# A change to a kernel

A Trainium2 kernel in raw Bass. Each change is traced through the code before it is run; then its result is given, and at the end why.

## The inputs

From the reference program:

~~~python
kernel_name = 'mk_flamingo_gated_d1_seqx_r4_d19e44'
~~~

The reference program's inputs, by name, type and shape:

~~~text
x: float32 [4, 512, 256]
ctx_768: float32 [4, 1024, 192]
g_xattn: float32 [1]
g_ffn: float32 [1]
L0_xattn_Wq: float32 [256, 256]
L0_xattn_bq: float32 [256]
L0_xattn_Wk: float32 [192, 256]
L0_xattn_bk: float32 [256]
L0_xattn_Wv: float32 [192, 256]
L0_xattn_bv: float32 [256]
L0_xattn_Wo: float32 [256, 256]
L0_xattn_bo: float32 [256]
L0_ffn_norm_weight: float32 [256]
L0_ffn_router_w: float32 [8, 256]
L0_ffn_sw1: float32 [256, 1024]
L0_ffn_sb1: float32 [1024]
L0_ffn_sw2: float32 [1024, 256]
L0_ffn_sb2: float32 [256]
L0_ffn_ew1: float32 [8, 256, 1024]
L0_ffn_eb1: float32 [8, 1024]
L0_ffn_ew2: float32 [8, 1024, 256]
L0_ffn_eb2: float32 [8, 256]
~~~

## The kernel

This version passes the check below. Parts that the changes do not touch are left out, as marked.

~~~python
from contextlib import ExitStack
import concourse.bass as bass
from concourse import mybir
ALU = mybir.AluOpType
ACT = mybir.ActivationFunctionType
# ... lines 6 to 11 stand in the diff
LN_EPS, RMS_EPS, TOP_EPS = 1e-5, 1e-8, 1e-6
Z_LOW, Z_HIGH = -88.7, 16.635533
CLAMP = 10000.0
LOGIT_SAFE, V_SAFE = 40.0, 1e24
def flamingo_block(nc, x, ctx_kv, g_xattn, g_ffn, wq, bq, wk, bk, wv, bv, wo, bo,
                   norm_w, router_w, sw1, sb1, sw2, sb2, ew1, eb1, ew2, eb2, out):
    B, NQ, D = x.shape
# ... lines 19 to 24 stand in the diff
    KT = NK // P
    KD = D // P
    CH = CK // 2
    HM = H // P
    GROUPS = HEADS // 4
    CHUNK = 2 * P
    SHARED = B * NQ // CHUNK
# ... lines 32 to 42 stand in the diff
    b1_cols = nc.dram_tensor("b1_cols", (E + 1, P, HM), F32).ap()
    with ExitStack() as top:
        def sem(name):
            return top.enter_context(nc.semaphore(name))
        def sb(name, shape, dt=F32, scope=top):
            return scope.enter_context(nc.sbuf_tensor(name, shape, dt))
        x_sb = sb("x_sb", [P, T, D])
        normed = sb("normed", [P, T, D])
        ident = sb("ident", [P, P])
# ... lines 52 to 57 stand in the diff
        logits = sb("logits", [P, T, E])
        rw_t = sb("rw_t", [P, KD, E])
        iota_e = sb("iota_e", [P, E])
        iota_s = sb("iota_s", [P, SLOTS])
# ... lines 62 to 67 left out
        half_neg = sb("half_neg", [P, QT])
        flag = sb("flag", [1, 1], I32)
        one = ExitStack()
        k_stack = sb("k_stack", [P, HEADS // 2, NK], F32R, one)
        q_stack = sb("q_stack", [P, HEADS // 2, 2, NQ], F32R, one)
# ... lines 73 to 106 stand in the diff
        on = [sb(f"on{i}", [P, HEADS, DH], F32, one) for i in range(2)]
        on_p = [[sb(f"on_p{i}{j}", [P, KD, P], F32R, one) for j in range(2)] for i in range(2)]
        r_sum = sb("r_sum", [P, HEADS], F32, one)
# ... lines 110 to 152 left out
        pv = [top.enter_context(nc.psum_tensor(f"pv{i}", [P, 512], F32)) for i in range(2)]
# ... lines 154 to 162 stand in the diff
        dve_step = sem("dve_step")
# ... lines 164 to 167 left out
        normed_done = sem("normed_done")
# ... lines 169 to 175 stand in the diff
        post_done = sem("post_done")
        post_read = sem("post_read")
        slow_stack = sem("slow_stack")
# ... lines 179 to 183 left out
        slow_max_in = [sem(f"slow_max_in{i}") for i in range(2)]
# ... lines 185 to 191 stand in the diff
        pv_done = sem("pv_done")
        pv_read = sem("pv_read")
        b1_read = sem("b1_read")
        b1_out = sem("b1_out")
# ... lines 196 to 205 left out
        w1_hi = sem("w1_hi")
# ... lines 207 to 218 left out
        gathered = [sem(f"gathered{i}") for i in range(4)]
# ... lines 220 to 298 stand in the diff
                pair = 0
                for n in range(B):
                    for g in range(GROUPS):
                        if n >= 1:
                            sp.wait_ge(slow_scores, 2 * KT * ((n - 1) * GROUPS + g + 1))
# ... lines 304 to 367 left out
            for t in range(T):
                sp.wait_ge(combined, t + 1)
                sp.dma_start(out_t[t], x_sb[:, t, :]).then_inc(stored, 16)
            sp.wait_ge(stored, 16 * T)
        @block.gpsimd
        def _(pool):
            count = [0]
            def step(ins):
# ... lines 376 to 422 stand in the diff
                step(nc.gpsimd.tensor_tensor(rt[:, :], rs[:, which, :], rs[:, which, :], ALU.mult))
                step(nc.gpsimd.tensor_tensor(rt[:, :], rt[:, :], ra[:, :], ALU.mult))
                step(nc.gpsimd.tensor_scalar(rt[:, :], rt[:, :], -0.5, 1.5, ALU.mult, ALU.add))
                nc.gpsimd.tensor_tensor(rs[:, which, :], rs[:, which, :], rt[:, :],
                                        ALU.mult).then_inc(rstd_done, 1)
                pool.wait_ge(rstd_done, rstd_at(which))
# ... lines 429 to 432 left out
            def norm_x(n):
                pool.wait_ge(stats_done, rstds[0] + 1)
                rsqrt(0, mv[:, 0, :, 1], 1.0, LN_EPS)
            def norm_mlp(n):
                pool.wait_ge(stats_done, rstds[0] + 1)
# ... lines 438 to 460 stand in the diff
                for pair in range(B * GROUPS * 2):
                    pool.wait_ge(slow_high, pair + 1)
                    both = high[pair % 2][:, :, :].rearrange("p a n -> p (a n)")
# ... lines 464 to 471 left out
            def w2_low(s):
# ... lines 473 to 475 left out
                nc.gpsimd.tensor_tensor(w2_p[s % 2][1][:, :, :], w2_raw[s % 2][:, :, :],
# ... lines 477 to 483 stand in the diff
                                            in_=normed[:, t, :], in_offset=None).then_inc(scattered, 16)
            for s in range(1, SLOTS + 1):
                w2_low(s)
            pool.wait_ge(y_out[0], 16 * ((SLOTS + 1) // 2))
            pool.wait_ge(y_out[1], 16 * (SLOTS // 2))
            for t in range(T):
                if t >= 4:
                    pool.wait_ge(combined, t - 3)
                for c in range(2):
                    pool.indirect_dma_start(out=y_in[t % 4][c][:, :], out_offset=None, in_=slot_y,
                                            in_offset=bass.IndirectOffsetOnAxis(ap=dest[:, c, t:t + 1], axis=0)
# ... lines 495 to 530 stand in the diff
# ... lines 531 to 533 left out
                    if ready is scores_done:
                        nc.scalar.activation(prob[w % 2][u % 2][:, :, :], sc[u % 2][:, :, :], ACT.Exp,
                                             scale=SCALE).then_inc(exp_done, 1)
# ... lines 537 to 587 left out
        def _(dve):
            v = nc.vector
            count = [0]
            def step(ins):
                count[0] += 1
                ins.then_inc(dve_step, 1)
                return count[0]
            def settle():
                dve.wait_ge(dve_step, count[0])
# ... lines 597 to 600 left out
            fill = [0]
# ... lines 602 to 612 left out
            def ln_x_stats(n):
                dve.wait_ge(loaded_x[n], 16)
                for t in range(QT):
                    last = stats(0, n * QT + t, t)
                    if t < QT - 1:
                        step(last)
                last.then_inc(stats_done, 1)
# ... lines 620 to 672 stand in the diff
                dve.wait_ge(checks_sum, 1)
                v.tensor_reduce(checks[0:1, 0:1], mb[0][0:1, 0:2], AX.X, ALU.add).then_inc(checks_done, 1)
# ... lines 675 to 682 stand in the diff
                bank = filled()
                tile = n * QT + t
                if kind == T1:
# ... lines 686 to 694 stand in the diff
                elif kind == T3:
                    step(v.tensor_tensor(stage_t[:, :], bank[:, 0:D], bo_bc[:, :], ALU.add))
                    settle()
                    v.scalar_tensor_tensor(x_sb[:, tile, :], stage_t[:, :], tanh_g[:, 0:1],
                                           x_sb[:, tile, :], ALU.mult, ALU.add).then_inc(post_read, 1)
                    dve.wait_ge(post_read, fill[0])
# ... lines 701 to 725 left out
            def rms_mlp(n):
                dve.wait_ge(rstd_done, stat_rounds[0])
                for t in range(QT):
                    last = v.scalar_tensor_tensor(normed[:, n * QT + t, :], normed[:, n * QT + t, :],
                                                  rs[:, 2, t:t + 1], nw_bc[:, :], ALU.mult, ALU.mult)
# ... lines 731 to 759 stand in the diff
                at = b * GROUPS + g
                dve.wait_ge(pv_done, (at + 1) * KT)
                v.tensor_copy(o_t[:, g, :], pv[at % 2][:, :]).then_inc(pv_read, 1)
# ... lines 763 to 975 left out
        def _(pe):
            mm = nc.tensor.matmul
# ... lines 978 to 982 left out
            fill = [0]
            def bank():
                fill[0] += 1
# ... lines 986 to 1018 stand in the diff
                    for u in range(2):
                        kt = 2 * j + u
                        last = product(dst[:, u * D:(u + 1) * D],
# ... lines 1022 to 1030 stand in the diff
                dst = bank()
                if kind == T1:
                    pe.wait_ge(pv_read, GROUPS * (n + 1))
                    for g in range(GROUPS):
                        last = nc.tensor.transpose(dst[:, g * P:(g + 1) * P], o_t[:, g, t * P:(t + 1) * P], ident[:, :])
                elif kind == T2:
                    pe.wait_ge(post_read, after(n, T1, t))
# ... lines 1038 to 1043 left out
                elif kind == T4:
                    pe.wait_ge(normed_done, n + 1)
                    for u in range(2):
                        for k in range(KD):
                            at = (u * KD + k) * P
# ... lines 1049 to 1060 left out
            def slow_at(b, g, i, kt):
                pair = (b * GROUPS + g) * 2 + i
                return 1 + pair * (1 + 5 * KT - 1) + 1 + 5 * (kt - 1) + 1
# ... lines 1064 to 1070 stand in the diff
                        pe.wait_ge(exp_done, u - 1)
# ... lines 1072 to 1074 left out
            def values(w):
# ... lines 1076 to 1080 left out
                for j in range(4):
# ... lines 1082 to 1089 stand in the diff
                last = nc.tensor.transpose(pv[1][:, k * E:(k + 1) * E], rw_rows[:, k * P:(k + 1) * P], ident[0:E, 0:E])
# ... lines 1091 to 1099 stand in the diff
# ... lines 1100 to 1108 left out
            def general_attention():
                u = 0
# ... lines 1111 to 1119 stand in the diff
                                    pe.wait_ge(slow_step, slow_at(b, g, i, kt))
                                elif i or g or b:
                                    pe.wait_ge(slow_high, (b * GROUPS + g) * 2 + i)
# ... lines 1123 to 1129 stand in the diff
                        scores(b * WS + s)
# ... lines 1131 to 1217 left out
~~~

## The check

Each version is built for the chip and then run in the instruction-level simulator with its race detector on. The run must end, and the outputs must be finite and agree with the reference within bounds. A version can fail by a data race, a semaphore race, a deadlock, NaN or inf, wrong values, a read of memory that it has not written, or a refusal by the build. The simulator fills memory that was never written with NaN and refuses most reads of bytes that still belong to an earlier tile.

## Change 1, to the kernel above

~~~diff
--- before.py
+++ after.py
@@ -6,6 +6,7 @@
 AX = mybir.AxisListType
 F32 = mybir.dt.float32
 F32R = mybir.dt.float32r
+BF16 = mybir.dt.bfloat16
 I32 = mybir.dt.int32
 U32 = mybir.dt.uint32
 P = 128
@@ -19,6 +20,7 @@
     _, NK, CK = ctx_kv.shape
     E, _, H = ew1.shape
     HEADS, DH = 16, 16
+    PH = P // DH
     SCALE = float(DH) ** -0.5
     QT = NQ // P
     T = B * QT
@@ -32,11 +34,12 @@
     SLOTS = (2 * B * NQ - E) // CHUNK + E
     CHUNKS = SHARED + SLOTS
     PASSES = ((0, 0), (0, 1), (1, 0))
+    DEEP = 4
     x_t = x.rearrange("b (t p) d -> b p t d", p=P)
     ctx_t = ctx_kv.rearrange("b (t p) c -> b p t c", p=P)
     out_t = out.rearrange("b (t p) d -> (b t) p d", p=P)
-    k_rows = nc.dram_tensor("k_rows", (B, 2, D, NK), F32).ap()
-    q_rows = nc.dram_tensor("q_rows", (B, 2, D, NQ), F32).ap()
+    k_rows = nc.dram_tensor("k_rows", (B, HEADS // 2, P, NK), F32).ap()
+    q_rows = nc.dram_tensor("q_rows", (B, HEADS // 2, P, NQ), F32).ap()
     slot_x = nc.dram_tensor("slot_x", (SLOTS * CHUNK, D), F32).ap()
     slot_y = nc.dram_tensor("slot_y", (SLOTS * CHUNK, D), F32).ap()
     maxima = nc.dram_tensor("maxima", (B, HEADS // 2, P, 2 * NQ), F32).ap()
@@ -52,6 +55,7 @@
         before = sb("before", [P, P])
         ones = sb("ones", [P, P])
         bo_bc = sb("bo_bc", [P, D])
+        bv_bc = sb("bv_bc", [P, D])
         nw_bc = sb("nw_bc", [P, D])
         tanh_g = sb("tanh_g", [P, 2])
         g_bc = sb("g_bc", [P, 2])
@@ -73,34 +77,31 @@
         v_sb = [sb(f"v{n}", [P, KT, HEADS, DH + 1], F32, one) for n in range(B)]
         wo_p = [sb(f"wo_p{i}", [P, KD, D], F32R, one) for i in range(2)]
         qkv = ExitStack()
-        ctx_raw = [sb(f"ctx_raw{i}", [P, KT, CK], F32, qkv) for i in range(2)]
+        ctx_raw = sb("ctx_raw", [P, KT, CK], F32, qkv)
         ctx_p = [sb(f"ctx_p{i}", [CH, 2, NK], F32R, qkv) for i in range(2)]
         xn_p = [sb(f"xn_p{i}", [P, KD, NQ], F32R, qkv) for i in range(2)]
         wq_p = [sb(f"wq_p{i}", [P, KD, D], F32R, qkv) for i in range(2)]
         wk_p = [sb(f"wk_p{i}", [CH, 2, D], F32R, qkv) for i in range(2)]
         wv_p = [sb(f"wv_p{i}", [CH, 2, D], F32R, qkv) for i in range(2)]
-        bv_bc = sb("bv_bc", [P, D], F32, qkv)
         qk_col = sb("qk_col", [P, 2 * KD], F32, qkv)
         bq_col, bk_col = qk_col[:, 0:KD], qk_col[:, KD:2 * KD]
-        head_of = sb("head_of", [P, P], F32R, qkv)
-        junk = sb("junk", [P, 512], F32, qkv)
+        head_of = sb("head_of", [P, HEADS + PH], F32R, qkv)
+        junk = sb("junk", [P, 512], BF16, qkv)
         v_ss = sb("v_ss", [P, B, KT // 2], F32, qkv)
-        norm2 = sb("norm2", [8, B, 6], I32, qkv)
-        k_max = sb("k_max", [8, B, KD], F32, qkv)
-        qk_max = sb("qk_max", [8, B, KD], F32, qkv)
+        norm2 = sb("norm2", [HEADS, B, 3], I32, qkv)
+        k_max = sb("k_max", [HEADS, B], F32, qkv)
+        qk_max = sb("qk_max", [HEADS, B], F32, qkv)
         checks = sb("checks", [P, 2], F32, qkv)
         v_ok = sb("v_ok", [P, B, KT // 2], F32, qkv)
-        zero = normed[:, T - 2:T, :]
         raw = ExitStack()
         w_raw = sb("w_raw", [P, 4, 512], F32, raw)
         bias_rows = sb("bias_rows", [P, P], F32, raw)
         b1_all = sb("b1_all", [P, E + 1, HM], F32, raw)
         rw_rows = sb("rw_rows", [E, D], F32, raw)
-        head_f = sb("head_f", [P, P], F32, raw)
+        head_f = sb("head_f", [P, HEADS + PH], F32, raw)
         raw.close()
-        stage_f = [sb(f"stage_f{i}", [P, 512], F32, qkv) for i in range(2)]
-        stage_s = [sb(f"stage_s{i}", [P, 512], F32R, qkv) for i in range(2)]
-        stage_p = [[sb(f"stage_p{i}{j}", [P, 512], F32R, qkv) for j in range(2)] for i in range(2)]
+        stage_s = [sb(f"stage_s{i}", [P, 512], F32R, qkv) for i in range(DEEP)]
+        stage_p = [[sb(f"stage_p{i}{j}", [P, 512], F32R, qkv) for j in range(2)] for i in range(DEEP)]
         qkv.close()
         prob = [[sb(f"prob{k}{i}", [P, 2, NQ], F32, one) for i in range(2)] for k in range(2)]
         o_t = sb("o_t", [P, GROUPS, NQ], F32, one)
@@ -154,9 +155,12 @@
         mb = [top.enter_context(nc.psum_tensor(f"mb{i}", [P, 512], F32)) for i in range(2)]
         loaded_x = [sem(f"loaded_x{n}") for n in range(B)]
         loaded_w = sem("loaded_w")
+        loaded_bias = sem("loaded_bias")
         loaded_small = sem("loaded_small")
-        loaded_ctx = [sem(f"loaded_ctx{i}") for i in range(2)]
+        loaded_ctx = sem("loaded_ctx")
+        ident_set = sem("ident_set")
         consts_set = sem("consts_set")
+        zeros_set = sem("zeros_set")
         zeros_out = sem("zeros_out")
         w_split = sem("w_split")
         tanh_done = sem("tanh_done")
@@ -169,7 +173,6 @@
         fill_done = sem("fill_done")
         act_read = sem("act_read")
         dve_read = sem("dve_read")
-        low_done = sem("low_done")
         checks_done = sem("checks_done")
         checks_sum = sem("checks_sum")
         flag_done = sem("flag_done")
@@ -185,7 +188,7 @@
         slow_num = sem("slow_num")
         slow_keep = sem("slow_keep")
         slow_logits = sem("slow_logits")
-        stage_out = [sem(f"stage_out{i}") for i in range(2)]
+        stage_out = [sem(f"stage_out{i}") for i in range(DEEP)]
         stack_in = [sem(f"stack_in{g}") for g in range(GROUPS)]
         scores_done = sem("scores_done")
         exp_done = sem("exp_done")
@@ -220,79 +223,103 @@
         combined = sem("combined")
         stored = sem("stored")
         TX, TC, Q, K, V, N = range(6)
-        PREP = ([(TX, i) for i in range(KD)] + [(TC, i) for i in range(4)] + [(Q, i) for i in range(KD)]
-                + [(K, i) for i in range(2 * KD)] + [(V, 0), (V, 1)] + [(N, i) for i in range(3 * KD)]
-                + [(V, i) for i in range(2, KT // 2)])
-        STAGES = 3 * KD
+        PREP = []
+        for n in range(B + 1):
+            if n < B:
+                PREP += [(n, TC, i) for i in range(4)]
+            if n:
+                PREP += [(n - 1, Q, m) for m in range(KD)]
+            if n < B:
+                PREP += [(n, K, i) for i in range(KD)]
+            if n:
+                PREP += [(n - 1, N, 2)]
+            if n < B:
+                PREP += [(n, K, 2), (n, K, 3), (n, N, 0), (n, V, 0), (n, V, 1), (n, N, 1),
+                         (n, V, 2), (n, V, 3)] + [(n, TX, i) for i in range(KD)]
         FILLS = len(PREP)
-        BY_ACT, BY_DVE = (TX, TC, Q, K, V), (TX, TC, V, N)
-        def count_of(n, i, kinds):
-            return (n * sum(k in kinds for k, _ in PREP) + sum(k in kinds for k, _ in PREP[:i + 1]))
-        def prep_bank(n, i):
-            f = (n * FILLS + i) % 8
+        STAGED = [(n, kind, j) for n, kind, j in PREP if kind in (Q, K)]
+        STAGES = len(STAGED)
+        BY_ACT = (TX, TC, Q, K, V)
+        def acts(f):
+            return sum(kind in BY_ACT for _, kind, _ in PREP[:f + 1])
+        def at(n, kind, j):
+            return PREP.index((n, kind, j))
+        def outs(i, s):
+            return 64 * ((s - i + DEEP - 1) // DEEP)
+        def prep_bank(f):
+            f %= 8
             return sc[f // 2][:, f % 2, :] if f < 4 else pv[f - 4][:, :] if f < 6 else mb[f - 6][:, :]
+        def norm_staged(n, which):
+            return [STAGED.index((n, Q, m) if which == 2 else (n, K, 2 * which + m)) for m in range(KD)]
+        def norm_of(s):
+            n, kind, j = STAGED[s]
+            return at(n, N, 2 if kind == Q else j // 2)
         T1, T2, T3, T4, T5 = range(5)
         POST = ((T1, 0), (T1, 1), (T2, 0), (T1, 2), (T2, 1), (T3, 0), (T1, 3), (T2, 2),
                 (T3, 1), (T2, 3), (T3, 2), (T3, 3), (T4, 0), (T5, 0), (T4, 1), (T5, 1))
         EARLY = 12
         LATE_AT = 24
         WS = GROUPS * KT
+        ZROWS = 64 * HEADS // 2 * NQ // D
+        ZEROS = -(-SLOTS * CHUNK // ZROWS)
+        STACK = 3 * 16
         def post_slot(b, s):
             if b == 0 or EARLY <= s < LATE_AT or s >= LATE_AT + len(POST) - EARLY:
                 return None
             return s if s < EARLY else EARLY + s - LATE_AT
         def after(n, kind, t):
             return n * len(POST) + POST.index((kind, t)) + 1
-        def norm_fill(s):
-            return s // STAGES * FILLS + PREP.index((N, s % STAGES)) + 1
-        CHECKS = 8 * B * KD + P * B * KT // 2
+        CHECKS = HEADS * B + P * B * KT // 2
         def hps(f):
             return sc[f % 4 // 2][:, f % 2, :].rearrange("p (r n) -> p r n", r=2)
         block = top.enter_context(nc.Block())
         @block.sync
         def _(sp):
-            sp.dma_start(x_sb[:, 0:QT, :], x_t[0]).then_inc(loaded_x[0], 16)
-            sp.dma_start(w_raw[:, 0, :].rearrange("p (k n) -> p k n", k=KD),
-                         wq.rearrange("(k p) n -> p k n", p=P)).then_inc(loaded_w, 16)
-            sp.dma_start(w_raw[0:CH, 1, :].rearrange("p (k n) -> p k n", k=2),
-                         wk.rearrange("(k p) n -> p k n", p=CH)).then_inc(loaded_w, 16)
-            sp.dma_start(w_raw[0:CH, 2, :].rearrange("p (k n) -> p k n", k=2),
-                         wv.rearrange("(k p) n -> p k n", p=CH)).then_inc(loaded_w, 16)
-            sp.dma_start(w_raw[:, 3, :].rearrange("p (k n) -> p k n", k=KD),
-                         wo.rearrange("(k p) n -> p k n", p=P)).then_inc(loaded_w, 16)
+            def load(dst, src, done):
+                sp.dma_start(dst, src).then_inc(done, 16)
+            load(ctx_raw[:, :, :], ctx_t[0], loaded_ctx)
+            load(w_raw[0:CH, 1, :].rearrange("p (k n) -> p k n", k=2), wk.rearrange("(k p) n -> p k n", p=CH), loaded_w)
+            load(w_raw[0:CH, 2, :].rearrange("p (k n) -> p k n", k=2), wv.rearrange("(k p) n -> p k n", p=CH), loaded_w)
+            load(x_sb[:, 0:QT, :], x_t[0], loaded_x[0])
+            load(w_raw[:, 0, :].rearrange("p (k n) -> p k n", k=KD), wq.rearrange("(k p) n -> p k n", p=P), loaded_w)
+            load(w_raw[:, 3, :].rearrange("p (k n) -> p k n", k=KD), wo.rearrange("(k p) n -> p k n", p=P), loaded_w)
             for n in range(1, B):
-                sp.dma_start(x_sb[:, n * QT:(n + 1) * QT, :], x_t[n]).then_inc(loaded_x[n], 16)
-            def write_rows(n):
-                for i in range(STAGES):
-                    s = n * STAGES + i
-                    sp.wait_ge(low_done, s + 1)
-                    for part in range(2):
-                        if i < KD:
-                            dst = q_rows[n, part, i * P:(i + 1) * P, :]
-                        else:
-                            m, half = (i - KD) // 2, (i - KD) % 2
-                            dst = k_rows[n, part, m * P:(m + 1) * P, half * 512:(half + 1) * 512]
-                        sp.dma_start(dst, stage_p[s % 2][part][:, :].bitcast(F32)).then_inc(stage_out[s % 2], 16)
+                load(x_sb[:, n * QT:(n + 1) * QT, :], x_t[n], loaded_x[n])
+            def write_rows(s):
+                n, kind, j = STAGED[s]
+                m, half = (j, 0) if kind == Q else (j % 2, j // 2)
+                rows = (q_rows if kind == Q else k_rows)[n, 4 * m:4 * m + 4].rearrange(
+                    "g (a b d) n -> (g a) b d n", a=2, b=4)
+                for part in range(2):
+                    if part == 0:
+                        sp.wait_ge(act_read, acts(at(*STAGED[s])) )
+                    else:
+                        sp.wait_ge(dve_read, at(*STAGED[s]) + 1)
+                    for dup in range(2):
+                        blk = part + 2 * dup if kind == Q else 2 * part + dup
+                        sp.dma_start(rows[:, blk, :, half * 512:half * 512 + 512],
+                                     stage_p[s % DEEP][part][:, :].bitcast(F32)).then_inc(stage_out[s % DEEP], 16)
             def load_stacks(n, g, done):
+                pairs = slice(2 * g, 2 * g + 2)
+                sp.dma_start(k_stack[:, pairs, :].bitcast(F32),
+                             k_rows[n, pairs].rearrange("g p n -> p g n")).then_inc(done, 16)
                 for a in range(2):
-                    for blk in range(4):
-                        at = 64 * a + 16 * blk
-                        for rows, stack, part in ((k_rows, k_stack, blk // 2), (q_rows, q_stack[:, :, a], blk % 2)):
-                            src = rows[n, part].rearrange("(pair a d) n -> a d pair n", a=2, d=DH)
-                            sp.dma_start(stack[at:at + DH, 2 * g:2 * g + 2, :].bitcast(F32),
-                                         src[a, :, 2 * g:2 * g + 2, :]).then_inc(done, 16)
+                    rows = slice(64 * a, 64 * a + 64)
+                    sp.dma_start(q_stack[rows, pairs, a, :].bitcast(F32),
+                                 q_rows[n, pairs, rows].rearrange("g p n -> p g n")).then_inc(done, 16)
             def next_stacks(n, g):
                 sp.wait_ge(scores_done, 2 * KT * ((n - 1) * GROUPS + g + 1))
                 load_stacks(n, g, stack_in[g])
-            write_rows(0)
-            sp.wait_ge(stage_out[0], 16 * STAGES)
-            sp.wait_ge(stage_out[1], 16 * STAGES)
-            for g in range(GROUPS):
-                load_stacks(0, g, stack_in[g])
-            for n in range(1, B):
-                write_rows(n)
-            sp.wait_ge(stage_out[0], 16 * STAGES * B)
-            sp.wait_ge(stage_out[1], 16 * STAGES * B)
+            first_q = max(norm_staged(0, 2))
+            for s in range(STAGES):
+                write_rows(s)
+                if s == first_q + DEEP - 1:
+                    for i in range(DEEP):
+                        sp.wait_ge(stage_out[i], outs(i, s + 1))
+                    for g in range(GROUPS):
+                        load_stacks(0, g, stack_in[g])
+            for i in range(DEEP):
+                sp.wait_ge(stage_out[i], outs(i, STAGES))
             sp.wait_ge(flag_done, 1)
             held = sp.value_load(flag[0:1, 0:1], min_val=0, max_val=CHECKS)
             with sp.If(held < CHECKS):
@@ -376,47 +403,18 @@
                 count[0] += 1
                 ins.then_inc(pool_step, 1)
                 pool.wait_ge(pool_step, count[0])
-            def row(v):
-                return v.rearrange("(a n) -> a n", a=1).to_broadcast([P, v.shape[0]])
-            for n in range(2):
-                pool.dma_start(ctx_raw[n][:, :, :], ctx_t[n]).then_inc(loaded_ctx[n], 16)
-            for dst, src in ((bv_bc, bv), (bo_bc, bo), (nw_bc, norm_w)):
-                pool.dma_start(dst[:, :], row(src)).then_inc(loaded_small, 16)
-            pool.dma_start(g_bc[:, 0:1], row(g_xattn)).then_inc(loaded_small, 16)
-            pool.dma_start(g_bc[:, 1:2], row(g_ffn)).then_inc(loaded_small, 16)
-            nb = HM * (E + 1)
-            pool.dma_start(bias_rows[nb:nb + KD, :], bq.rearrange("(k p) -> k p", p=P)).then_inc(loaded_small, 16)
-            pool.dma_start(bias_rows[nb + KD:nb + 2 * KD, :],
-                           bk.rearrange("(k p) -> k p", p=P)).then_inc(loaded_small, 16)
-            pool.dma_start(bias_rows[0:HM, :], sb1.rearrange("(m p) -> m p", p=P)).then_inc(loaded_small, 16)
-            pool.dma_start(bias_rows[HM:HM * (E + 1), :],
-                           eb1.rearrange("e (m p) -> (e m) p", p=P)).then_inc(loaded_small, 16)
-            pool.dma_start(rw_rows[:, :], router_w).then_inc(loaded_small, 16)
             step(nc.gpsimd.memset(ident[:, :], 0.0))
             step(nc.gpsimd.affine_select(out=ident[:, :], in_=ident[:, :], compare_op=ALU.not_equal,
                                          fill=1.0, base=0, pattern=[[-1, P]], channel_multiplier=1))
-            step(nc.gpsimd.memset(before[:, :], 1.0))
-            step(nc.gpsimd.affine_select(out=before[:, :], in_=before[:, :], compare_op=ALU.is_gt,
-                                         fill=0.0, base=0, pattern=[[1, P]], channel_multiplier=-1))
-            step(nc.gpsimd.memset(ones[:, :], 1.0))
-            step(nc.gpsimd.memset(zero[:, :, :], 0.0))
-            step(nc.gpsimd.memset(half_neg[:, :], -0.5))
-            step(nc.gpsimd.iota(iota_e[:, :], pattern=[[1, E]], base=0, channel_multiplier=0,
-                                allow_small_or_imprecise_dtypes=True))
-            step(nc.gpsimd.iota(iota_s[:, :], pattern=[[1, SLOTS]], base=0, channel_multiplier=0,
-                                allow_small_or_imprecise_dtypes=True))
             step(nc.gpsimd.memset(head_f[:, :], 1.0))
             step(nc.gpsimd.affine_select(out=head_f[:, :], in_=head_f[:, :], compare_op=ALU.is_ge,
-                                         fill=0.0, base=0, pattern=[[-DH, P]], channel_multiplier=1))
+                                         fill=0.0, base=PH * DH, pattern=[[-DH, HEADS + PH]], channel_multiplier=1))
             step(nc.gpsimd.affine_select(out=head_f[:, :], in_=head_f[:, :], compare_op=ALU.is_ge,
-                                         fill=0.0, base=DH - 1, pattern=[[DH, P]], channel_multiplier=-1))
-            step(nc.gpsimd.tensor_copy(head_of[:, :], head_f[:, :]))
-            for v in v_sb:
-                step(nc.gpsimd.memset(v[:, :, :, DH:DH + 1], 1.0))
-            pool.nop().then_inc(consts_set, 1)
-            for j in range(SLOTS):
-                pool.dma_start(slot_x[j * CHUNK:(j + 1) * CHUNK, :].rearrange("(t p) d -> p t d", p=P),
-                               zero[:, :, :]).then_inc(zeros_out, 16)
+                                         fill=0.0, base=DH - 1 - PH * DH, pattern=[[DH, HEADS + PH]],
+                                         channel_multiplier=-1))
+            step(nc.gpsimd.memset(half_neg[:, :], -0.5))
+            nc.gpsimd.tensor_copy(head_of[:, :], head_f[:, :]).then_inc(ident_set, 1)
+            pool.wait_ge(ident_set, 1)
             def rsqrt(which, src, scale, eps):
                 step(nc.gpsimd.tensor_scalar(ra[:, :], src, scale, eps, ALU.mult, ALU.add))
                 step(nc.gpsimd.tensor_tensor(rs[:, which, :], ra[:, :], half_neg[:, :], ALU.pow))
@@ -438,23 +436,26 @@
                 rsqrt(1, mv[:, 1, :, 1], 1.0, LN_EPS)
                 pool.wait_ge(stats_done, rstds[0] + 1)
                 rsqrt(2, ssq[:, :], 1.0 / D, RMS_EPS)
-            def stage_low(n, i):
-                s = n * STAGES + i
-                pool.wait_ge(act_read, count_of(n, PREP.index((Q, 0)) + i, BY_ACT))
-                if s >= 2:
-                    pool.wait_ge(fill_done, norm_fill(s - 2))
-                step(nc.gpsimd.tensor_tensor(stage_s[s % 2][:, :], stage_f[s % 2][:, :], stage_f[s % 2][:, :], ALU.mult))
-                nc.gpsimd.tensor_tensor(stage_p[s % 2][1][:, :], stage_f[s % 2][:, :],
-                                        stage_p[s % 2][0][:, :].bitcast(F32), ALU.subtract).then_inc(low_done, 1)
             norm_x(0)
-            for n in range(B):
-                for i in range(STAGES):
-                    stage_low(n, i)
-                    if i == 1 and n + 1 < B:
-                        norm_x(n + 1)
-                if n + 2 < B:
-                    pool.wait_ge(fill_done, n * FILLS + 6)
-                    pool.dma_start(ctx_raw[n % 2][:, :, :], ctx_t[n + 2]).then_inc(loaded_ctx[n % 2], 16)
+            step(nc.gpsimd.memset(before[:, :], 1.0))
+            step(nc.gpsimd.affine_select(out=before[:, :], in_=before[:, :], compare_op=ALU.is_gt,
+                                         fill=0.0, base=0, pattern=[[1, P]], channel_multiplier=-1))
+            step(nc.gpsimd.memset(ones[:, :], 1.0))
+            step(nc.gpsimd.iota(iota_e[:, :], pattern=[[1, E]], base=0, channel_multiplier=0,
+                                allow_small_or_imprecise_dtypes=True))
+            step(nc.gpsimd.iota(iota_s[:, :], pattern=[[1, SLOTS]], base=0, channel_multiplier=0,
+                                allow_small_or_imprecise_dtypes=True))
+            for v in v_sb:
+                step(nc.gpsimd.memset(v[:, :, :, DH:DH + 1], 1.0))
+            pool.nop().then_inc(consts_set, 1)
+            pool.wait_ge(zeros_set, 1)
+            for r0 in range(0, SLOTS * CHUNK, ZROWS):
+                nz = min(ZROWS, SLOTS * CHUNK - r0) // 64
+                pool.dma_start(slot_x[r0:r0 + 64 * nz, :].rearrange("(p r) d -> p r d", p=64),
+                               q_stack[64:P, :, 0, :].bitcast(F32).rearrange("p g (r d) -> p g r d", d=D)[:, 0:nz // 2]
+                               ).then_inc(zeros_out, 16)
+            for n in range(1, B):
+                norm_x(n)
             pool.wait_ge(flag_done, 1)
             held = pool.value_load(flag[0:1, 0:1], min_val=0, max_val=CHECKS)
             with pool.If(held < CHECKS):
@@ -477,7 +478,7 @@
                                         w2_p[s % 2][0][:, :, :].bitcast(F32), ALU.subtract).then_inc(w2_lo, 1)
             w2_low(0)
             pool.wait_ge(dest_done, 1)
-            pool.wait_ge(zeros_out, 16 * SLOTS)
+            pool.wait_ge(zeros_out, 16 * ZEROS)
             for t in range(T):
                 for c in range(2):
                     pool.indirect_dma_start(out=slot_x, out_offset=bass.IndirectOffsetOnAxis(ap=dest[:, c, t:t + 1], axis=0),
@@ -495,36 +496,51 @@
                                             ).then_inc(gathered[t % 4], 16)
         @block.scalar
         def _(act):
-            act.wait_ge(loaded_small, 16 * 10)
-            nc.scalar.activation(tanh_g[:, :], g_bc[:, :], ACT.Tanh).then_inc(tanh_done, 1)
+            def row(v):
+                return v.rearrange("(a n) -> a n", a=1).to_broadcast([P, v.shape[0]])
+            nb = HM * (E + 1)
+            for dst, src in ((bias_rows[nb:nb + KD, :], bq.rearrange("(k p) -> k p", p=P)),
+                             (bias_rows[nb + KD:nb + 2 * KD, :], bk.rearrange("(k p) -> k p", p=P)),
+                             (bias_rows[0:HM, :], sb1.rearrange("(m p) -> m p", p=P)),
+                             (bias_rows[HM:nb, :], eb1.rearrange("e (m p) -> (e m) p", p=P)),
+                             (rw_rows[:, :], router_w)):
+                act.dma_start(dst, src).then_inc(loaded_bias, 16)
+            for dst, src in ((bv_bc[:, :], row(bv)), (bo_bc[:, :], row(bo)), (nw_bc[:, :], row(norm_w)),
+                             (g_bc[:, 0:1], row(g_xattn)), (g_bc[:, 1:2], row(g_ffn))):
+                act.dma_start(dst, src).then_inc(loaded_small, 16)
             act.wait_ge(b1_read, 2)
             act.dma_start(b1_cols.rearrange("s p m -> p s m"), b1_all[:, :, :]).then_inc(b1_out, 16)
-            act.wait_ge(consts_set, 1)
-            for n in range(B):
-                for i, (kind, j) in enumerate(PREP):
-                    if kind == N:
-                        continue
-                    act.wait_ge(fill_done, n * FILLS + i + 1)
-                    bank = prep_bank(n, i)
-                    if kind == TX:
-                        last = nc.scalar.activation(xn_p[0][:, j, :], bank, ACT.Copy)
-                    elif kind == TC:
-                        k, half = j // 2, j % 2
-                        last = nc.scalar.activation(ctx_p[0][:, k, half * 512:half * 512 + 512],
-                                                    bank[0:CH, :], ACT.Copy)
-                    elif kind == V:
-                        act.wait_ge(act_read, count_of(n, i, BY_ACT) - 1)
-                        last = nc.scalar.activation(junk[:, :], bank, ACT.Square, accum_out=v_ss[:, n, j:j + 1])
-                    else:
-                        s = n * STAGES + (j if kind == Q else KD + j)
-                        if s >= 2:
-                            act.wait_ge(stage_out[s % 2], 32 * (s // 2))
-                        if s == 0:
-                            act.wait_ge(b1_out, 16)
-                        bias = bq_col[:, j:j + 1] if kind == Q else bk_col[:, j // 2:j // 2 + 1]
-                        nc.scalar.activation(stage_f[s % 2][:, :], bank, ACT.Identity, bias=bias)
-                        last = nc.scalar.activation(stage_p[s % 2][0][:, :], bank, ACT.Identity, bias=bias)
-                    last.then_inc(act_read, 1)
+            s = 0
+            for f, (n, kind, j) in enumerate(PREP):
+                if kind == N:
+                    continue
+                act.wait_ge(fill_done, f + 1)
+                bank = prep_bank(f)
+                if kind == TX:
+                    last = nc.scalar.activation(xn_p[0][:, j, :], bank, ACT.Copy)
+                elif kind == TC:
+                    k, half = j % 2, j // 2
+                    last = nc.scalar.activation(ctx_p[0][:, k, half * 512:half * 512 + 512],
+                                                bank[0:CH, :], ACT.Copy)
+                elif kind == V:
+                    act.wait_ge(act_read, acts(f) - 1)
+                    last = nc.scalar.activation(junk[:, :], bank, ACT.Square, accum_out=v_ss[:, n, j:j + 1])
+                else:
+                    bias = bq_col[:, j:j + 1] if kind == Q else bk_col[:, j % 2:j % 2 + 1]
+                    if s == 0:
+                        act.wait_ge(b1_out, 16)
+                        act.wait_ge(w_split, 4)
+                    if s >= DEEP:
+                        act.wait_ge(fill_done, norm_of(s - DEEP) + 1)
+                        act.wait_ge(stage_out[s % DEEP], outs(s % DEEP, s))
+                    nc.scalar.activation(stage_s[s % DEEP][:, :], bank, ACT.Square, bias=bias)
+                    last = nc.scalar.activation(stage_p[s % DEEP][0][:, :], bank, ACT.Identity, bias=bias)
+                    s += 1
+                last.then_inc(act_read, 1)
+                if (kind, j) == (TC, 3) and n + 1 < B:
+                    act.dma_start(ctx_raw[:, :, :], ctx_t[n + 1]).then_inc(loaded_ctx, 16)
+            act.wait_ge(loaded_small, 16 * 5)
+            nc.scalar.activation(tanh_g[:, :], g_bc[:, :], ACT.Tanh).then_inc(tanh_done, 1)
             def exponentials(ready):
                 for u in range(2 * B * WS):
                     w = u // 2
@@ -620,53 +636,49 @@
                 stat_rounds[0] += 1
             def ln_x(n):
                 dve.wait_ge(rstd_done, stat_rounds[0])
-                if n == B - 1:
-                    dve.wait_ge(zeros_out, 16 * SLOTS)
                 for t in range(QT):
                     last = v.tensor_scalar(normed[:, n * QT + t, :], x_sb[:, n * QT + t, :], mv[:, 0, t, 0:1],
                                            rs[:, 0, t:t + 1], ALU.subtract, ALU.mult)
                     if t < QT - 1:
                         step(last)
                 last.then_inc(xn_done, 1)
-            def prep(n, i):
-                kind, j = PREP[i]
-                bank = prep_bank(n, i)
+            def prep(f):
+                n, kind, j = PREP[f]
+                bank = prep_bank(f)
+                if kind == N:
+                    dve.wait_ge(fill_done, f + 1)
+                else:
+                    dve.wait_ge(act_read, acts(f))
                 if kind == TX:
-                    dve.wait_ge(act_read, count_of(n, i, BY_ACT))
-                    v.tensor_tensor(xn_p[1][:, j, :], bank, xn_p[0][:, j, :].bitcast(F32),
-                                    ALU.subtract).then_inc(dve_read, 1)
+                    last = v.tensor_tensor(xn_p[1][:, j, :], bank, xn_p[0][:, j, :].bitcast(F32), ALU.subtract)
                 elif kind == TC:
-                    dve.wait_ge(act_read, count_of(n, i, BY_ACT))
-                    k, at = j // 2, slice(j % 2 * 512, j % 2 * 512 + 512)
-                    v.tensor_tensor(ctx_p[1][:, k, at], bank[0:CH, :], ctx_p[0][:, k, at].bitcast(F32),
-                                    ALU.subtract).then_inc(dve_read, 1)
+                    k, cols = j % 2, slice(j // 2 * 512, j // 2 * 512 + 512)
+                    last = v.tensor_tensor(ctx_p[1][:, k, cols], bank[0:CH, :], ctx_p[0][:, k, cols].bitcast(F32),
+                                           ALU.subtract)
                 elif kind == N:
-                    dve.wait_ge(fill_done, n * FILLS + i + 1)
-                    v.tensor_reduce(norm2[:, n, j:j + 1], bank[0:8, :].bitcast(I32), AX.X, ALU.max
-                                    ).then_inc(dve_read, 1)
+                    last = v.tensor_reduce(norm2[:, n, j:j + 1], bank[0:HEADS, :].bitcast(I32), AX.X,
+                                           ALU.max)
                 elif kind == V:
-                    dve.wait_ge(act_read, count_of(n, i, BY_ACT))
-                    for u in range(2):
-                        last = v.tensor_tensor(
-                            v_sb[n][:, 2 * j + u, :, 0:DH],
-                            bank[:, u * D:(u + 1) * D].rearrange("p (h d) -> p h d", h=HEADS),
-                            bv_bc[:, :].rearrange("p (h d) -> p h d", h=HEADS), ALU.add)
-                        if u == 0:
-                            step(last)
-                    last.then_inc(dve_read, 1)
+                    last = v.tensor_copy(v_sb[n][:, 2 * j:2 * j + 2, :, 0:DH].rearrange("p t h d -> p (t h) d"),
+                                         bank.rearrange("p (h d) -> p h d", d=DH))
+                else:
+                    s = STAGED.index((n, kind, j))
+                    if s >= DEEP:
+                        dve.wait_ge(stage_out[s % DEEP], outs(s % DEEP, s))
+                    bias = bq_col[:, j:j + 1] if kind == Q else bk_col[:, j % 2:j % 2 + 1]
+                    last = v.scalar_tensor_tensor(stage_p[s % DEEP][1][:, :], bank, bias,
+                                                  stage_p[s % DEEP][0][:, :].bitcast(F32), ALU.add, ALU.subtract)
+                last.then_inc(dve_read, 1)
             def check():
-                dve.wait_ge(dve_read, count_of(B - 1, FILLS - 1, BY_DVE))
-                m2 = norm2[:, :, :].bitcast(F32)
-                k4 = m2[:, :, KD:].rearrange("p n (m h) -> p n m h", h=2)
-                step(v.tensor_tensor(k_max[:, :, :].bitcast(I32), norm2[:, :, KD:].rearrange("p n (m h) -> p n m h", h=2)[:, :, :, 0],
-                                     norm2[:, :, KD:].rearrange("p n (m h) -> p n m h", h=2)[:, :, :, 1], ALU.max))
+                dve.wait_ge(dve_read, FILLS)
+                step(v.tensor_tensor(k_max[:, :].bitcast(I32), norm2[:, :, 0], norm2[:, :, 1], ALU.max))
                 step(v.memset(checks[:, :], 0.0))
                 settle()
-                step(v.tensor_tensor(qk_max[:, :, :], k_max[:, :, :], m2[:, :, 0:KD], ALU.mult))
-                settle()
-                step(v.tensor_scalar(qk_max[:, :, :], qk_max[:, :, :], (LOGIT_SAFE / SCALE) ** 2, None, ALU.is_le))
-                settle()
-                step(v.tensor_reduce(checks[0:8, 0:1], qk_max[:, :, :], AX.XY, ALU.add))
+                step(v.tensor_tensor(qk_max[:, :], k_max[:, :], norm2[:, :, 2].bitcast(F32), ALU.mult))
+                settle()
+                step(v.tensor_scalar(qk_max[:, :], qk_max[:, :], (LOGIT_SAFE / SCALE) ** 2, None, ALU.is_le))
+                settle()
+                step(v.tensor_reduce(checks[0:HEADS, 0:1], qk_max[:, :], AX.X, ALU.add))
                 step(v.tensor_scalar(v_ok[:, :, :], v_ss[:, :, :], V_SAFE, None, ALU.is_le))
                 settle()
                 v.tensor_reduce(checks[:, 1:2], v_ok[:, :, :], AX.XY, ALU.add).then_inc(checks_done, 1)
@@ -675,8 +687,8 @@
                 dve.wait_ge(checks_done, 2)
                 for bank in pv:
                     step(v.memset(bank[:, :], 0.0))
-                dve.wait_ge(stage_out[0], 16 * STAGES * B)
-                dve.wait_ge(stage_out[1], 16 * STAGES * B)
+                for i in range(DEEP):
+                    dve.wait_ge(stage_out[i], outs(i, STAGES))
                 v.tensor_copy(flag[:, :], checks[0:1, 0:1]).then_inc(flag_done, 1)
             def post(n, i):
                 kind, t = POST[i]
@@ -686,9 +698,12 @@
                     o4 = bank[:, :].rearrange("p (h c) -> p h c", h=HEADS)
                     step(v.reciprocal(r_sum[:, :], o4[:, :, DH]))
                     settle()
-                    v.tensor_tensor(on[t % 2][:, :, :], o4[:, :, 0:DH],
-                                    r_sum[:, :].unsqueeze(2).to_broadcast([P, HEADS, DH]),
-                                    ALU.mult).then_inc(post_read, 1)
+                    step(v.tensor_tensor(on[t % 2][:, :, :], o4[:, :, 0:DH],
+                                         r_sum[:, :].unsqueeze(2).to_broadcast([P, HEADS, DH]), ALU.mult))
+                    settle()
+                    v.tensor_tensor(on[t % 2][:, :, :].rearrange("p h d -> p (h d)"),
+                                    on[t % 2][:, :, :].rearrange("p h d -> p (h d)"), bv_bc[:, :],
+                                    ALU.add).then_inc(post_read, 1)
                 elif kind == T2:
                     src = bank[:, 0:KD * P].rearrange("p (k n) -> p k n", k=KD)
                     split(on_p[t % 2][0][:, :, :], on_p[t % 2][1][:, :, :], src).then_inc(post_read, 1)
@@ -731,29 +746,26 @@
                     if t < QT - 1:
                         step(last)
                 last.then_inc(normed_done, 1)
-            for a in range(2):
-                step(v.memset(q_stack[64 * (1 - a):64 * (2 - a), :, a, :].bitcast(F32), 0.0))
+            step(v.memset(q_stack[0:64, :, 1, :].bitcast(F32), 0.0))
+            v.memset(q_stack[64:P, :, 0, :].bitcast(F32), 0.0).then_inc(zeros_set, 1)
             dve.wait_ge(loaded_w, 64)
             for i, (w, rows) in enumerate(((wq_p, P), (wk_p, CH), (wv_p, CH), (wo_p, P))):
                 raw = w_raw[0:rows, i, :].rearrange("p (k n) -> p k n", k=2)
                 split(w[0][:, :, :], w[1][:, :, :], raw).then_inc(w_split, 1)
             ln_x_stats(0)
-            ln_x(0)
-            dve.wait_ge(loaded_small, 160)
-            dve.wait_ge(consts_set, 1)
             dve.wait_ge(b1_read, 1)
             step(v.tensor_copy(b1_all[:, :, :], pv[0][:, 0:HM * (E + 1)].rearrange("p (s m) -> p s m", s=E + 1)))
             step(v.tensor_copy(qk_col[:, :], pv[0][:, HM * (E + 1):HM * (E + 1) + 2 * KD]))
             v.tensor_copy(rw_t[:, :, :], pv[1][:, 0:KD * E].rearrange("p (k e) -> p k e", k=KD)
                           ).then_inc(b1_read, 1)
-            for n in range(B):
-                for i, (kind, j) in enumerate(PREP):
-                    if n + 1 < B and (kind, j) == (Q, 0):
-                        ln_x_stats(n + 1)
-                    if n + 1 < B and (kind, j) == (V, 0):
-                        ln_x(n + 1)
-                    if kind in BY_DVE:
-                        prep(n, i)
+            for f, (n, kind, j) in enumerate(PREP):
+                if (kind, j) == (TC, 2):
+                    ln_x(n)
+                if n + 1 < B and (kind, j) == (V, 3):
+                    ln_x_stats(n + 1)
+                prep(f)
+            dve.wait_ge(loaded_small, 80)
+            dve.wait_ge(consts_set, 1)
             check()
             dve.wait_ge(tanh_done, 1)
             def heads_out(b, g):
@@ -986,33 +998,28 @@
                 if fill[0] > 2:
                     pe.wait_ge(post_read, fill[0] - 2)
                 return mb[(fill[0] - 1) % 2]
-            def prep(n, i):
-                kind, j = PREP[i]
-                dst = prep_bank(n, i)
-                f = n * FILLS + i
+            def prep(f):
+                n, kind, j = PREP[f]
+                dst = prep_bank(f)
                 if f >= 8:
-                    bn, bi = (f - 8) // FILLS, (f - 8) % FILLS
-                    if PREP[bi][0] in BY_DVE:
-                        pe.wait_ge(dve_read, count_of(bn, bi, BY_DVE))
-                    else:
-                        pe.wait_ge(act_read, count_of(bn, bi, BY_ACT))
+                    pe.wait_ge(dve_read, f - 7)
                 if kind == TX:
                     pe.wait_ge(xn_done, n + 1)
                     for t in range(QT):
                         last = nc.tensor.transpose(dst[:, t * P:(t + 1) * P],
                                                    normed[:, n * QT + t, j * P:(j + 1) * P], ident[:, :])
                 elif kind == TC:
-                    k, half = j // 2, j % 2
-                    pe.wait_ge(loaded_ctx[n % 2], 16 * (n // 2 + 1))
+                    k, half = j % 2, j // 2
+                    pe.wait_ge(loaded_ctx, 16 * (n + 1))
                     for t in range(4):
                         last = nc.tensor.transpose(dst[0:CH, t * P:(t + 1) * P],
-                                                   ctx_raw[n % 2][:, 4 * half + t, k * CH:(k + 1) * CH], ident[:, :])
+                                                   ctx_raw[:, 4 * half + t, k * CH:(k + 1) * CH], ident[:, :])
                 elif kind == Q:
-                    pe.wait_ge(dve_read, count_of(n, 1, BY_DVE))
+                    pe.wait_ge(dve_read, at(n, TX, KD - 1) + 1)
                     last = product(dst, lambda a, k: wq_p[a][:, k, j * P:(j + 1) * P], lambda a, k: xn_p[a][:, k, :])
                 elif kind == K:
-                    m, half = j // 2, j % 2
-                    pe.wait_ge(dve_read, count_of(n, 5, BY_DVE))
+                    m, half = j % 2, j // 2
+                    pe.wait_ge(dve_read, at(n, TC, 2 * half + 1) + 1)
                     last = product(dst, lambda a, k: wk_p[a][:, k, m * P:(m + 1) * P],
                                    lambda a, k: ctx_p[a][:, k, half * 512:half * 512 + 512])
                 elif kind == V:
@@ -1022,9 +1029,11 @@
                                        lambda a, k: ctx_p[a][:, k, kt * P:(kt + 1) * P],
                                        lambda a, k: wv_p[a][:, k, :])
                 else:
-                    s = n * STAGES + j
-                    pe.wait_ge(low_done, s + 1)
-                    last = mm(dst, head_of[:, :], stage_s[s % 2][:, :], start=True, stop=True)
+                    for m, s in enumerate(norm_staged(n, j)):
+                        pe.wait_ge(act_read, acts(at(*STAGED[s])))
+                        first_col = PH * (KD - 1 - m)
+                        last = mm(dst[0:HEADS, :], head_of[:, first_col:first_col + HEADS], stage_s[s % DEEP][:, :],
+                                  start=(m == 0), stop=(m == KD - 1))
                 last.then_inc(fill_done, 1)
             def post(n, i):
                 kind, t = POST[i]
@@ -1064,7 +1073,7 @@
             def scores(w):
                 b, g, kt = w // WS, w % WS // KT, w % KT
                 if kt == 0:
-                    pe.wait_ge(stack_in[g], 256 * (b + 1))
+                    pe.wait_ge(stack_in[g], STACK * (b + 1))
                 for i in range(2):
                     u = 2 * w + i
                     if u >= 2:
@@ -1082,8 +1091,8 @@
                     last = mm(pv[gg % 2][32 * j:32 * j + DH + 1, :], v_sb[b][:, kt, 4 * g + j, :],
                               prob[w % 2][j // 2][:, j % 2, :], start=(kt == 0), stop=(kt == KT - 1))
                 last.then_inc(pv_done, 1)
-            pe.wait_ge(consts_set, 1)
-            pe.wait_ge(loaded_small, 160)
+            pe.wait_ge(ident_set, 1)
+            pe.wait_ge(loaded_bias, 80)
             nrows = HM * (E + 1) + 2 * KD
             nc.tensor.transpose(pv[0][:, 0:nrows], bias_rows[0:nrows, :], ident[0:nrows, 0:nrows])
             for k in range(KD):
@@ -1091,9 +1100,9 @@
             last.then_inc(b1_read, 1)
             pe.wait_ge(w_split, 4)
             pe.wait_ge(b1_read, 2)
-            for n in range(B):
-                for i in range(FILLS):
-                    prep(n, i)
+            for f in range(FILLS):
+                prep(f)
+            pe.wait_ge(consts_set, 1)
             pe.wait_ge(checks_done, 1)
             mm(mb[0][0:1, 0:2], ones[:, 0:1], checks[:, :], start=True, stop=True).then_inc(checks_sum, 1)
             def fast_attention():
@@ -1111,9 +1120,9 @@
                 for b in range(B):
                     for g in range(GROUPS):
                         if b:
-                            pe.wait_ge(slow_stack, 256 * ((b - 1) * GROUPS + g + 1))
+                            pe.wait_ge(slow_stack, STACK * ((b - 1) * GROUPS + g + 1))
                         else:
-                            pe.wait_ge(stack_in[g], 256)
+                            pe.wait_ge(stack_in[g], STACK)
                         for i in range(2):
                             for kt in range(KT):
                                 if kt:
@@ -1123,7 +1132,7 @@
                                 for a in range(2):
                                     last = score(i, a, g, kt)
                                 last.then_inc(slow_scores, 1)
-                pe.wait_ge(slow_stack, 256 * B * GROUPS)
+                pe.wait_ge(slow_stack, STACK * B * GROUPS)
                 pe.wait_ge(slow_keep, 1)
                 for b in range(B):
                     for s in range(WS):
~~~

### Trace

1. Hunks in order.
- Constants: `BF16`, `PH = 8`, `DEEP = 4`. `k_rows`/`q_rows` become `(B, 8, 128, n)`.
- SBUF: `bv_bc` moves to `top`, `ctx_raw` becomes one buffer, `head_of`/`head_f` have 24 columns, `junk` is bf16, `norm2`/`k_max`/`qk_max` have 16 rows. The alias `zero` and `stage_f` go; `stage_s`/`stage_p` are four deep.
- Semaphores: `loaded_bias`, `ident_set`, `zeros_set` are new, `loaded_ctx` is single, `low_done` goes, and `stage_out` has four.
- `PREP` becomes a flat list over images; helpers `acts`, `at`, `outs`, `norm_of` are new.
- SP: new load order, `write_rows(s)` with four DMAs, `load_stacks` with three.
- Pool: small loads and `stage_low` removed, constants later, zero rows taken from `q_stack[64:P, :, 0, :]`.
- ACT: small loads, the later context loads, stage writes.
- DVE: low halves, a plain V copy, a reordered `ln_x` without its `zeros_out` wait, new `check`, `bv_bc` added in T1.
- PE: every bank reuse waits `dve_read`, two matmuls make a norm, stack waits use 48.

2. PREP by hand. Image 0 takes fills 0–15: TC0–3, K0, K1, K2, K3, N0, V0, V1, N1, V2, V3, TX0, TX1. Image 1 takes 16–34: TC 16–19, Q of image 0 at 20 and 21, K0/K1 at 22 and 23, N2 of image 0 at 24, K2/K3 at 25 and 26, N0 at 27. The last section holds only Q, Q, N2.
Fill 8 reuses bank 0 after `pe.wait_ge(dve_read, f - 7)`, value 1. DVE handles every fill and, for non-N kinds, first waits `act_read, acts(f)`, so both PSUM readers have finished.

3. Can the four-deep ring deadlock? Stages 0–3 are K of image 0, 4–5 its Q, 6–9 K of image 1. At s=4 (fill 20) ACT needs `norm_of(0)` = fill 8 and `outs(0,4)` = 64·(7//4) = 64, which is the four DMAs of s=0. At s=8 (fill 25) it needs fill 24, which needs only stages 4 and 5. At s=10 it needs fill 27. Each required fill precedes the one ACT is handling, and SP's DMAs for s wait only on stage s. No cycle appears.
The final `outs(i, STAGES)` counts every stage congruent to i. All four DMAs must land to reach the waited value, and the next user of the slot is blocked until then.

4. Do stage tiles overwrite live `raw` data? Before its first stage write ACT has waited `b1_read, 2`, `b1_out, 16` and `w_split, 4`. Those cover the PE reads of `bias_rows`/`rw_rows`, the DMA of `b1_all` and the DVE reads of `w_raw`. `head_f` was read before `ident_set`, which PE awaits before its transposes.

5. Context reload. ACT reloads `ctx_raw` after handling TC3, whose `act.wait_ge(fill_done, f + 1)` follows the last transpose. PE then waits `16 * (n + 1)`. Image n+1's load is issued only after n's was consumed, so the shared count is unambiguous.

6. Norms. Column c of `head_f` is one for 16(c−8) ≤ p ≤ 16(c−8)+15. For m=0 the slice 8:24 puts eight heads in rows 0–7; for m=1 the slice 0:16 puts them in rows 8–15. One start/stop group fills 16 rows. `CHECKS = HEADS * B + ...` matches the 16·B comparisons.

7. Stack layout. Eight heads of block m go to `(g a)`, giving dst `[8, 16, 512]` against src `[128, 512]`. Are unequal shapes accepted? Both sides hold the same 65,536 elements, so they are likely accepted; the SBUF side keeps partitions in dim 0. K uses block `2*part+dup`, Q uses `part+2*dup`, which are the old `blk // 2` and `blk % 2`. Three loads give 48 = `STACK`. SP's slow-path body is left out.

8. V bias. V is now copied unbiased and T1 adds `bv_bc` after dividing by the sum column; softmax weights sum to one, so this is equal. The multiply is stepped and settled before the in-place add, and `loaded_small, 80` precedes it. The ones column is memset by Pool while DVE copies columns 0:16; the elements are disjoint, and PE waits `consts_set` before attention.

9. Low half on DVE: `(bank + bias) - high` has one PSUM tensor input, one SBUF tensor and an SBUF scalar, which is legal. `junk` in bf16 is discarded and `v_ss` stays fp32.

10. The zero DMA. Source: `q_stack[64:P, :, 0, :]`, written by the memset that increments `zeros_set`, which Pool waits. `load_stacks` writes rows 64–127 only at a=1, so the zeros are not overwritten while the tensor lives. Count: 64·8·512/256 = 1024 rows per DMA, and `ZEROS` is the ceiling.

11. Who orders the end of that read? Before, the source was `normed`, and DVE waited `zeros_out` before writing it. That wait in `ln_x` is deleted. The only printed wait now is `pool.wait_ge(zeros_out, 16 * ZEROS)`, after `w2_low(0)` and `dest_done`.
`q_stack` belongs to `one`, a scope separate from `top` and so meant to be released. It sits 32 KiB past the scope's base, behind `k_stack` (8·1024·4 bytes), and is 32 KiB long. Later MLP buffers would reuse that space.

12. Can a later writer be ordered otherwise? `scores_done`, `stack_in`, `flag_done` and `stage_out` all follow other accesses; none follows completion of the zero DMA. Pool issues it and continues to `norm_x` and `flag_done` without waiting. Program order on the Pool queue gives issue, not completion; the skill says only the full semaphore count shows that a DMA has finished. Shared-expert weight loads and splits, and Pool's `w2_low(0)` itself, precede the `zeros_out` wait. A write of theirs over old `q_stack` bytes is unordered with the DMA's read. The lines that close `one` and place the MLP buffers are left out, so the overlap is likely rather than shown.

13. Forecast. Ring, banks, norms and layout close. The riskiest access is the zero DMA's read of phase-scoped `q_stack`, whose completion only Pool awaits, and late. A race detector would report a write into the recycled space against that read, so a data race is the likelier result. If the MLP buffers do not reuse those bytes before Pool's wait, the version should pass.

Verdict before the run: it fails with a data race (chance of passing: 46 in 100).

### Result

The version failed with a data race.

~~~text
RaceCondition: Single-core race (core 0)
WRITE(w1_p00) without proper synchronization with prior op READ(q_stack) that updates zeros_out to 80, but this WRITE only waited on zeros_out >= 0. The prior op is SDMA packets on SWDGE queue 0 (qPoolDynamic) engines 0,1,2,3,4,5,6,7,8,9,10,11,12,13,14,15 (#4 on engine 0).
Prior Instruction I-1444 :  PL DMACopy out=[dt.float32@slot_x_set+1048576:[[512, 512], [1, 1], [1, 512]]] in=[dt.float32@q_stack_set+524288:[[8192, 64], [1024, 8], [1, 512]]] queue=qPoolDynamic mode=Copy oob_is_err=True cce_op=AluOpType.bypass single_packet=False ant_dge_precooked=False  update:S[zeros_out]+=16
Current Instruction I-3719 : ACT Activation wait:S[raw1_in0]>=16 out=[dt.float32r@w1_p00_set:[[2048, 128], [1, 2048]]] in=[dt.float32@w1_raw0_set:[[2048, 128], [1, 2048]], 0, 1, 0] func=ActivationFunctionType.Copy  update:S[w1_hi]++1
~~~

## Trying a fix

Steps 11 and 12 found this: the SWDGE read of `q_stack` that brings `zeros_out` to 80 is awaited only by Pool, while the ACT write of `w1_p00` has just `raw1_in0` >= 16. A wait before `flag_done` on DVE orders every later phase after the read.

~~~diff
--- before.py
+++ after.py
@@ -690,4 +690,5 @@
                 for i in range(DEEP):
                     dve.wait_ge(stage_out[i], outs(i, STAGES))
+                dve.wait_ge(zeros_out, 16 * ZEROS)
                 v.tensor_copy(flag[:, :], checks[0:1, 0:1]).then_inc(flag_done, 1)
             def post(n, i):
~~~

DVE now raises `flag_done` only after all `ZEROS` transfers have landed, and SP waits for it before branching, so loads behind the branch and the ACT write they feed likely inherit the order. Pool issues the transfers before its own `flag_done` wait, so no cycle appears. The count is the final total, so no uncounted increment exists. The remaining risk is an early prefetch in a left-out line or a later fault the first one hid. Chance of passing: 85 in 100.

The patched version passed the check.

The run confirms that the patch orders every access that the race detector follows; the patched version was not run on a chip. It cures the fault. DVE now holds `flag_done` for the zero DMAs, so their tail no longer overlaps attention, which only the later writers of `q_stack` bytes required. That SP's loads pass on the order was a guess at left-out lines. A wait in ACT before its first write to `w1_p00` would order the reported write. Whether it would also order every other later writer of those bytes rests on left-out lines.

## Why change 1 failed

The deciding rule is the Trainium skill's: only the full completion count shows that a DMA has finished; its issue shows nothing. Before the change the source was `normed`, opened in `top`, and `ln_x` waited `dve.wait_ge(zeros_out, 16 * SLOTS)` before DVE overwrote it. The change reads `q_stack` instead, whose bytes `w1_p00` takes over, and deletes that wait; ACT's write of `w1_p00` then follows no wait that covers the completion of the zero DMAs.

On a chip the hazard is real in principle, but the DMA is issued long before, and `pool.wait_ge(zeros_out, 16 * ZEROS)` precedes the scatter, so stray bytes would likely stay in unused slot rows. Harm there is unclear and not run.

The trace in hindsight. The forecast was right. Steps 11 and 12 decided it and hold.

One step is false. Step 3 says that SP's DMAs for s "wait only on stage s". At s = `first_q + DEEP - 1` = 5 + 3 = 8, SP also waits for all four `stage_out` counts, so stage 9's DMAs stand behind those too. They count DMAs already issued, so the absence of a cycle holds.

Steps 11 to 13 rested on left-out lines for the reuse of the `q_stack` bytes; the message settles that. Of the writers that step 12 lists, the message shows a weight split: it is ACT's high part. The patched version passed with the missing wait added, so no second fault was hidden behind this one in the check.

To carry over. When a change moves a DMA's source into a buffer whose bytes are used again later, or deletes a wait on that DMA's semaphore, check that every later compute write of those bytes is ordered after the DMA's completion, not just after the issue.
